# A change to a kernel

A Trainium2 kernel in raw Bass. Each change is traced through the code before it is run; then its result is given, and at the end why.

## The inputs

From the reference program:

~~~python
kernel_name = 'mk_vit_tower_cls_d1_tok_img768_r4_37ea9d'
~~~

The reference program's inputs, by name, type and shape:

~~~text
x: float32 [8, 3, 128, 128]
cls_tok: float32 [1, 1, 192]
L0_tok_patch_w: float32 [192, 3, 16, 16]
L0_tok_patch_b: float32 [192]
L0_tok_ln_g: float32 [192]
L0_tok_ln_b: float32 [192]
L0_tok_qkv_w: float32 [192, 576]
L0_tok_qkv_b: float32 [576]
L0_tok_proj_w: float32 [192, 192]
L0_tok_proj_b: float32 [192]
L0_tok_ff1_w: float32 [192, 768]
L0_tok_ff1_b: float32 [768]
L0_tok_ff2_w: float32 [768, 192]
L0_tok_ff2_b: float32 [192]
L0_attn_qkv_w: float32 [576, 192]
L0_attn_proj_w: float32 [192, 192]
L0_attn_proj_b: float32 [192]
L0_attn_rand_matrix: float32 [12, 16, 32]
L0_ffn_norm1_w: float32 [192]
L0_ffn_norm1_b: float32 [192]
L0_ffn_qkv_w: float32 [576, 192]
L0_ffn_qkv_b: float32 [576]
L0_ffn_proj_w: float32 [192, 192]
L0_ffn_proj_b: float32 [192]
L0_ffn_norm2_w: float32 [192]
L0_ffn_norm2_b: float32 [192]
L0_ffn_w_gate: float32 [192, 8]
L0_ffn_W1: float32 [8, 192, 768]
L0_ffn_b1: float32 [8, 768]
L0_ffn_W2: float32 [8, 768, 192]
L0_ffn_b2: float32 [8, 192]
~~~

## The kernel

This version passes the check below. Parts that the changes do not touch are left out, as marked.

~~~python
from contextlib import ExitStack
import numpy as np
import concourse.bass as bass
from concourse import mybir
F32 = mybir.dt.float32
F32R = mybir.dt.float32r
ALU = mybir.AluOpType
ACT = mybir.ActivationFunctionType
AXX = mybir.AxisListType.X
IMAGES = 8
PATCHES = 64
TOKENS = PATCHES + 1
D = 192
CH = 96
KC = D // CH
HEADS = 12
HD = D // HEADS
PAD = 32
HPC = 128 // PAD
HC = HEADS // HPC
HIDDEN = 768
FC = HIDDEN // 128
EXPERTS = 8
GROUPS = 2
GI = IMAGES // GROUPS
ALL = IMAGES * TOKENS
NG = GI * TOKENS
GATE_ROWS = 104
GATE_TILES = ALL // GATE_ROWS
EPS = 1e-5
DENOM_EPS = 1e-12
FEATURES = 2 * HD
SCALE = float(HD) ** -0.5
COLS96 = ["patch_b", "tok_ln_g", "tok_ln_b", "tok_ff2_b", "tok_proj_b", "perf_proj_b",
          "n1_w", "n1_b", "ffn_proj_b", "n2_w", "n2_b", "cls"]
COLS128 = [("tok_ff1_b", FC), ("tok_q_b", HC), ("tok_k_b", HC), ("tok_v_b", HC),
           ("ffn_q_b", HC), ("ffn_k_b", HC), ("ffn_v_b", HC), ("b1", EXPERTS * FC),
           ("feat_add", 1), ("feat_mul", 1)]
def build_tower(nc, dram, out):
    ctx = ExitStack()
    with ctx:
        def sem(name):
            return ctx.enter_context(nc.semaphore(name))
# ... lines 44 to 48 left out
        def place(name, shape, at, dt=F32):
            return nc.alloc_sbuf_tensor_at(name, shape, dt, offset=at)
        def own(name, shape, dt=F32):
# ... lines 52 to 58 stand in the diff
        mean_w = own("mean_w", [CH, CH])
        cols96 = own("cols96", [CH, 2 * len(COLS96)])
        cols128 = own("cols128", [128, sum(w for _, w in COLS128)])
        w_gate = own("w_gate", [CH, KC, EXPERTS])
        b2 = own("b2", [EXPERTS, D])
        proj_b_eff = own("proj_b_eff", [CH, 2, KC])
        eps_col = own("eps_col", [CH, 1])
# ... lines 66 to 75 left out
        x2 = own("x2", [CH, KC, ALL])
        xp = own("xp", [CH, KC, ALL])
        nrm = own("nrm", [CH, KC, ALL])
        at_xc = reserve(4 * KC * ALL)
        at_sq = reserve(4 * KC * ALL)
        at_z = reserve(4 * KC * ALL)
        xc = place("xc", [CH, KC, ALL], at_xc)
# ... lines 83 to 88 stand in the diff
        x1 = xp
        at_s1 = reserve(4 * (2 * KC * HIDDEN + 2 * FC * D))
# ... lines 91 to 99 left out
        wv = {"tok": tok_place("tok_wv", [CH, KC, D])}
        wo = {"tok": tok_place("tok_wo", [128, HC, D])}
        for blk in ("perf", "ffn"):
# ... lines 103 to 107 left out
        at_u = reserve(4 * 4 * FC * ALL)
        patches = place("patches", [128, FC, IMAGES * PATCHES], at_u + 4 * FC * ALL)
        patch_w = place("patch_w", [128, FC, D], at_u + 4 * 2 * FC * ALL)
        hid = place("hid", [128, FC, IMAGES * PATCHES], at_u)
        kbd = place("kbd", [128, HC, HPC, ALL], at_u + 4 * FC * ALL)
        qT = place("qT", [128, HC, ALL], at_u + 4 * 3 * FC * ALL)
        oT = place("oT", [128, HC, ALL], at_u + 4 * 3 * FC * ALL + 4 * HC * ALL)
        prob = place("prob", [TOKENS, HEADS, TOKENS], at_u)
        eprob = place("eprob", [TOKENS, HEADS, TOKENS], at_u + 3136)
        probT = place("probT", [TOKENS, HEADS, TOKENS], at_u + 6272)
# ... lines 118 to 125 stand in the diff
        rowmax = own("rowmax", [TOKENS, HEADS])
        den = own("den", [128, HC, TOKENS])
        rden = own("rden", [128, HC, TOKENS])
        lden = own("lden", [128, HC, TOKENS])
        kfeat = own("kfeat", [TOKENS, HC * 128])
        kvbd = own("kvbd", [128, HC, 128])
        w1f = own("w1f", [CH, KC, HIDDEN])
        w2f = own("w2f", [128, FC, D])
        n1, n2 = 4 * KC * HIDDEN, 4 * FC * D
        at_s = [reserve(2 * n1 + 2 * n2), at_s1]
        w1h = [place(f"w1h{s}", [CH, KC, HIDDEN], at_s[s], F32R) for s in range(2)]
        w1l = [place(f"w1l{s}", [CH, KC, HIDDEN], at_s[s] + n1, F32R) for s in range(2)]
# ... lines 138 to 145 stand in the diff
        xl = own("xl", [CH, KC, ALL], F32R)
        logit = own("logit", [GATE_ROWS, GATE_TILES, EXPERTS])
        cmp_gt = own("cmp_gt", [GATE_ROWS, GATE_TILES, EXPERTS, EXPERTS])
        cmp_eq = own("cmp_eq", [GATE_ROWS, GATE_TILES, EXPERTS, EXPERTS])
        rank = own("rank", [GATE_ROWS, GATE_TILES * EXPERTS])
        gsum = own("gsum", [GATE_ROWS, GATE_TILES])
# ... lines 152 to 166 stand in the diff
        id0_ready = sem("id0_ready")
        consts_set = sem("consts_set")
# ... lines 169 to 171 left out
        ln_var = sem("ln_var")
# ... lines 173 to 178 stand in the diff
        ff2_ready = sem("ff2_ready")
# ... lines 180 to 185 left out
        q_copied = sem("q_copied")
        x_copied = sem("x_copied")
        s_ready = sem("s_ready")
        max_ready = sem("max_ready")
        sub_done = sem("sub_done")
        exp_done = sem("exp_done")
        pt_ready = sem("pt_ready")
        pt_taken = sem("pt_taken")
        v_ready = sem("v_ready")
        v_taken = sem("v_taken")
        o_ready = sem("o_ready")
        den_ready = sem("den_ready")
        den_log = sem("den_log")
        rden_ready = sem("rden_ready")
        o_done = sem("o_done")
# ... lines 201 to 203 left out
        proj_taken = sem("proj_taken")
# ... lines 205 to 211 left out
        kv_ready = sem("kv_ready")
        kv_taken = sem("kv_taken")
        clamp_done = sem("clamp_done")
        perf_vready = sem("perf_vready")
        perf_vtaken = sem("perf_vtaken")
        perf_oready = sem("perf_oready")
        perf_den = sem("perf_den")
        perf_rden = sem("perf_rden")
        perf_odone = sem("perf_odone")
        xh_ready = sem("xh_ready")
        xl_ready = sem("xl_ready")
        gl_ready = sem("gl_ready")
        gchain = sem("gchain")
        gexp = sem("gexp")
        gt_ready = sem("gt_ready")
        gt_taken = sem("gt_taken")
# ... lines 228 to 235 left out
        e1_ready = sem("e1_ready")
        e1_gelu = sem("e1_gelu")
        gated = sem("gated")
        h_hi = sem("h_hi")
        h_lo = sem("h_lo")
        y_ready = sem("y_ready")
        base_ready = sem("base_ready")
        out_ready = sem("out_ready")
        stored = sem("stored")
        block = ctx.enter_context(nc.Block())
        def cols(g, tokens):
            return slice(g * GI * tokens, (g + 1) * GI * tokens)
        MEAN, VAR, PT0, VB, OB = (4, 5), (6, 7), 3, 5, 6
# ... lines 249 to 254 stand in the diff
                    sp.dma_start(w1f[:], dram["w1"][0]).then_inc(w1_loaded, 16)
                    sp.dma_start(w2f[:], dram["w2"][0]).then_inc(w2_loaded, 16)
            sp.wait_ge(gt_taken, 2)
            sp.dma_start(gates_dram, gates_T[:]).then_inc(g_stored, 16)
            sp.wait_ge(g_stored, 16)
            sp.dma_start(gate_b[0][:], gates_dram[0:1, :].partition_broadcast(128)).then_inc(g_loaded[0], 16)
            def next_expert(u, s, row):
                sp.wait_ge(w1_lo, u)
                sp.dma_start(w1f[:], row(dram["w1"])).then_inc(w1_loaded, 16)
                sp.wait_ge(w2_lo, u)
                sp.dma_start(w2f[:], row(dram["w2"])).then_inc(w2_loaded, 16)
# ... lines 266 to 268 left out
            sp.dma_start(gate_b[1][:], gates_dram[1:2, :].partition_broadcast(128)).then_inc(g_loaded[1], 16)
            next_expert(1, 1, lambda w: w[1])
# ... lines 271 to 279 stand in the diff
            sp.wait_ge(stored, 16 * GROUPS)
        @block.gpsimd
        def _(pool):
# ... lines 283 to 294 left out
            def lo1(s, u):
                pool.wait_ge(w1_hi, u + 1)
                nc.gpsimd.tensor_tensor(w1l[s][:], w1f[:], w1h[s][:].bitcast(F32), ALU.subtract).then_inc(w1_lo, 1)
            def lo2(s, u):
                pool.wait_ge(w2_hi, u + 1)
                nc.gpsimd.tensor_tensor(w2l[s][:], w2f[:], w2h[s][:].bitcast(F32), ALU.subtract).then_inc(w2_lo, 1)
# ... lines 301 to 303 left out
            pool.wait_ge(f_done, 2 * GROUPS * HC)
# ... lines 305 to 310 stand in the diff
                lo2(s, u)
            iteration(0, 0)
# ... lines 313 to 317 left out
        def _(act):
            def layernorm(n, T):
                for g in range(GROUPS):
                    c = cols(g, T)
                    act.wait_ge(ln_xc, GROUPS * n + g + 1)
                    if n:
                        act.wait_ge(ln_var, GROUPS * n)
                    nc.scalar.activation(sq[:, :, c], xc[:, :, c], ACT.Square).then_inc(ln_sq, 1)
                for g in range(GROUPS):
                    c = cols(g, T)
                    v = GROUPS * n + g + 1
                    act.wait_ge(ln_var, v)
                    nc.scalar.activation(rstd[:, c], ps[0:CH, VAR[g], 0:GI * T], ACT.Ln,
# ... lines 331 to 343 stand in the diff
                        t = (f * GROUPS + g) * FC + m
                        act.wait_ge(ff1_ready, t + 1)
                        nc.scalar.activation(hid[:, m, cols(g, PATCHES)], ps[:, t % 4, 0:GI * PATCHES],
                                             ACT.Gelu_apprx_tanh, bias=col("tok_ff1_b", m)).then_inc(ff1_gelu, 1)
# ... lines 348 to 354 left out
            def attention(a, T):
                def exp(b):
                    n = IMAGES * a + b
                    act.wait_ge(sub_done, n + 1)
                    act.wait_ge(pt_ready, n)
                    nc.scalar.activation(eprob[0:T, :, 0:T], prob[0:T, :, 0:T], ACT.Exp,
                                         scale=SCALE).then_inc(exp_done, 1)
                def take_v(b):
                    n = IMAGES * a + b
                    act.wait_ge(v_ready, n + 1)
                    nc.scalar.copy(vpad[0:T, :, 0:HD],
                                   ps[0:T, VB, 0:D].rearrange("p (h d) -> p h d", d=HD)).then_inc(v_taken, 1)
                def take_pt(b):
                    n = IMAGES * a + b
                    act.wait_ge(pt_ready, n + 1)
                    half = HEADS // 2
                    for j in range(2):
                        last = nc.scalar.copy(
                            probT[0:T, half * j:half * (j + 1), 0:T],
                            ps[0:T, PT0 + j, 0:half * T].rearrange("p (h t) -> p h t", t=T))
                    last.then_inc(pt_taken, 1)
                def reciprocal(b):
                    n = IMAGES * a + b
                    act.wait_ge(den_ready, n + 1)
                    nc.scalar.activation(lden[:, :, 0:T], den[:, :, 0:T], ACT.Ln).then_inc(den_log, 1)
                    act.wait_ge(den_log, n + 1)
                    nc.scalar.activation(rden[:, :, 0:T], lden[:, :, 0:T], ACT.Exp,
# ... lines 382 to 393 stand in the diff
            exp_and_log()
            act.wait_ge(loaded["cols96"], 16)
            for g in range(GROUPS):
                for m in range(KC):
                    act.wait_ge(patch_ready, 2 * g + m + 1)
                    last = nc.scalar.activation(tokx[:, m, cols(g, PATCHES)],
                                                ps[0:CH, 2 * g + m, 0:GI * PATCHES], ACT.Identity,
                                                bias=vec("patch_b", m))
# ... lines 402 to 414 left out
            for g in range(GROUPS):
                for c in range(2 * HC):
# ... lines 417 to 420 left out
                    nc.scalar.activation(flin[:, t % 2, :], ps[:, t % 4, 0:NG], ACT.Identity,
                                         scale=col("feat_mul", 0), bias=col("feat_add", 0)).then_inc(f_lin, 1)
            for g in range(GROUPS):
                for c in range(HC):
                    t = HC * g + c
# ... lines 426 to 431 stand in the diff
                act.wait_ge(perf_vready, b + 1)
# ... lines 433 to 447 stand in the diff
                act.wait_ge(w1_loaded, 16 * (u + 1))
                nc.scalar.copy(w1h[s][:], w1f[:]).then_inc(w1_hi, 1)
# ... lines 450 to 475 stand in the diff
                for g in range(GROUPS):
                    c, v = cols(g, T), GROUPS * n + g + 1
                    wait_src(g)
                    dve.wait_ge(ln_mean, v)
                    mean = ps[0:CH, MEAN[g], 0:GI * T].unsqueeze(1).to_broadcast([CH, KC, GI * T])
                    nc.vector.tensor_tensor(xc[:, :, c], src[:, :, c], mean, ALU.subtract).then_inc(ln_xc, 1)
                for g in range(GROUPS):
                    c, v = cols(g, T), GROUPS * n + g + 1
                    dve.wait_ge(ln_rstd, v)
                    dve.wait_ge(ln_xc, v)
                    r = rstd[:, c].unsqueeze(1).to_broadcast([CH, KC, GI * T])
                    nc.vector.tensor_tensor((dst or z)[:, :, c], xc[:, :, c], r, ALU.mult).then_inc(ln_z, 1)
            def take_k(a, T, bias):
                for g in range(GROUPS):
                    for c in range(HC):
                        t = (a * GROUPS + g) * HC + c
                        dve.wait_ge(k_ready, t + 1)
                        nc.vector.scalar_tensor_tensor(
                            kbd[:, c, :, cols(g, T)],
                            ps[:, 2 + t % 2, 0:GI * T].unsqueeze(1).to_broadcast([128, HPC, GI * T]),
                            col(bias, c),
                            headmask[:].unsqueeze(2).to_broadcast([128, HPC, GI * T]),
# ... lines 498 to 505 stand in the diff
                                            AXX, ALU.max).then_inc(max_ready, 1)
                    dve.wait_ge(max_ready, n + 1)
                    dve.wait_ge(exp_done, n)
                    m = rowmax[0:T, :].rearrange("p (c h) -> p c h", c=HC).unsqueeze(3).to_broadcast(
                        [T, HC, HPC, T])
# ... lines 511 to 530 stand in the diff
                        dve.wait_ge(proj_ready, 4 * p + 2 * g + m + 1)
                        fn(m, cols(g, T), ps[0:CH, 4 + 2 * g + m, 0:GI * T]).then_inc(proj_taken, 1)
            def proj_bias(i, name):
                dve.wait_ge(pbe_ready, i + 1)
                nc.vector.tensor_tensor(proj_b_eff[:, i, :], ps[0:CH, 7, 0:KC], vec(name),
                                        ALU.add).then_inc(pbe_done, 1)
# ... lines 537 to 542 stand in the diff
                last = nc.vector.tensor_scalar(pos_b[:, c, :], pos[:, c, :], vec("tok_ln_b", c), None, ALU.add)
            last.then_inc(posb_ready, 1)
            layernorm(0, PATCHES, tokx, lambda g: dve.wait_ge(tokx_ready, g + 1))
            dve.wait_ge(posb_ready, 1)
            for g in range(GROUPS):
                c = cols(g, PATCHES)
                dve.wait_ge(ln_z, g + 1)
# ... lines 550 to 576 left out
            layernorm(1, TOKENS, h, lambda g: dve.wait_ge(ff2_taken, 4 + 2 * (g + 1)), nrm)
            for g in range(GROUPS):
                for c in range(2 * HC):
                    t = 2 * HC * g + c
                    dve.wait_ge(f_lin, t + 1)
# ... lines 582 to 622 stand in the diff
                ins.then_inc(gchain, 1)
                dve.wait_ge(gchain, steps[0])
# ... lines 625 to 631 stand in the diff
            step(nc.vector.tensor_tensor(cmp_eq[:], other, own_e, ALU.is_equal))
            step(nc.vector.tensor_tensor(cmp_eq[:], cmp_eq[:],
# ... lines 634 to 644 left out
            step(nc.vector.reciprocal(gsum[:], gsum[:]))
            step(nc.vector.tensor_tensor(gates[:], gates[:],
# ... lines 647 to 663 stand in the diff
                iteration(2 * i + 1, 1, i)
# ... lines 665 to 674 left out
        def _(pe):
            def product(dst, pairs):
                for i, (lhsT, rhs) in enumerate(pairs):
                    last = nc.tensor.matmul(dst, lhsT, rhs, start=i == 0, stop=i == len(pairs) - 1)
                return last
            def layernorm(n, T, src, wait_src):
                for g in range(GROUPS):
                    wait_src(g)
                    product(ps[0:CH, MEAN[g], 0:GI * T],
                            [(mean_w[:], src[:, k, cols(g, T)]) for k in range(KC)]).then_inc(ln_mean, 1)
                for g in range(GROUPS):
                    pe.wait_ge(ln_sq, GROUPS * n + g + 1)
                    product(ps[0:CH, VAR[g], 0:GI * T],
                            [(mean_w[:], sq[:, k, cols(g, T)]) for k in range(KC)]).then_inc(ln_var, 1)
# ... lines 689 to 721 left out
            def values(b, k, T, blk, bank, taken, before, done):
                pe.wait_ge(x_copied, IMAGES * k + b + 1)
                if not (isinstance(b, int) and before + b == 0):
                    pe.wait_ge(taken, before + b)
# ... lines 726 to 776 stand in the diff
                    for m in range(KC):
                        product(ps[0:CH, 4 + 2 * g + m, 0:GI * T],
                                [(wo[blk][:, c, m * CH:(m + 1) * CH], oT[:, c, cols(g, T)])
                                 for c in range(HC)]).then_inc(proj_ready, 1)
# ... lines 781 to 792 stand in the diff
            feed_forward(0, id0, lambda g: pe.wait_ge(id0_ready, g + 1))
            have("tok_wq", "tok_wk", "tok_wv", "tok_wo", "ident", "cols128")
            queries_keys(0, "tok", PATCHES, ffo, lambda g: pe.wait_ge(ff2_taken, 2 * (g + 1)))
            value_bias("tok", "tok_v_b")
            attention(0, 0, PATCHES, "tok")
            project("tok", PATCHES, lambda g: pe.wait_ge(o_done, GI * (g + 1)))
            feed_forward(1, x1, lambda g: pe.wait_ge(proj_taken, 2 * (g + 1)))
# ... lines 800 to 856 left out
            keys_values(IMAGES - 1)
# ... lines 858 to 887 stand in the diff
                    pe.wait_ge(e1_gelu, t - 1)
# ... lines 889 to 896 left out
                last.then_inc(e1_ready, 1)
            def second_layer(u, s, m, last_expert=False):
                pe.wait_ge(h_lo, FC * u + m + 1)
                for g in range(GROUPS):
                    c = cols(g, TOKENS)
                    for o in range(KC):
# ... lines 903 to 911 stand in the diff
                pe.wait_ge(w1_lo, u + 1)
                for m in range(FC):
                    first_layer(u, s, m)
                    if m == 0:
                        pe.wait_ge(w2_lo, u)
                    second_layer(u - 1, 1 - s, m)
            pe.wait_ge(xl_ready, GROUPS)
# ... lines 919 to 924 stand in the diff
            iteration(EXPERTS - 1, 1)
            pe.wait_ge(w2_lo, EXPERTS)
            for m in range(FC):
                second_layer(EXPERTS - 1, 1, m, last_expert=True)
# ... lines 929 to 936 left out
def layout(a):
# ... lines 938 to 959 left out
    for blk, w, p in (("tok", a["L0_tok_qkv_w"], a["L0_tok_proj_w"]),
                      ("perf", a["L0_attn_qkv_w"].T, a["L0_attn_proj_w"].T),
                      ("ffn", a["L0_ffn_qkv_w"].T, a["L0_ffn_proj_w"].T)):
# ... lines 963 to 987 left out
    for blk, bias in (("tok", a["L0_tok_qkv_b"]), ("ffn", a["L0_ffn_qkv_b"])):
        for i, n in enumerate("qkv"):
            v128[f"{blk}_{n}_b"] = pad_vec(bias[i * D:(i + 1) * D])
    o["cols128"] = np.concatenate([v128[n] for n, _ in COLS128], axis=1)
# ... lines 992 to 998 stand in the diff
    o["mean_w"] = np.full((CH, CH), 1.0 / D, np.float32)
    return {k: np.ascontiguousarray(v, dtype=np.float32) for k, v in o.items()}
def kernel(**inputs):
# ... lines 1002 to 1004 left out
    arrays, dram = {}, {}
    for name, v in layout({k: np.asarray(v) for k, v in inputs.items()}).items():
        arrays[f"in_{name}"] = v
        dram[name] = nc.dram_tensor(f"in_{name}", v.shape, F32, kind="ExternalInput").ap()
# ... lines 1009 to 1012 left out
~~~

## The check

Each version is built for the chip and then run in the instruction-level simulator with its race detector on. The run must end, and the outputs must be finite and agree with the reference within bounds. A version can fail by a data race, a semaphore race, a deadlock, NaN or inf, wrong values, a read of memory that it has not written, or a refusal by the build. The simulator fills memory that was never written with NaN and refuses most reads of bytes that still belong to an earlier tile.

## Change 1, to the kernel above

~~~diff
--- before.py
+++ after.py
@@ -52,7 +52,6 @@
             return place(name, shape, reserve(4 * int(np.prod(shape[1:]))), dt)
         ident = own("ident", [128, 128])
         headmask = own("headmask", [128, HPC])
-        blockmask = own("blockmask", [128, 128])
         earlier = own("earlier", [128, EXPERTS, EXPERTS])
         pos = own("pos", [CH, KC, PATCHES])
         pos_b = own("pos_b", [CH, KC, PATCHES])
@@ -83,6 +82,7 @@
         sq = place("sq", [CH, KC, ALL], at_sq)
         z = place("z", [CH, KC, ALL], at_z)
         rstd = own("rstd", [CH, ALL])
+        rstd2 = place("rstd2", [CH, ALL], at_sq)
         tokx = place("tokx", [CH, KC, IMAGES * PATCHES], at_z)
         id0 = x2
         ffo = nrm
@@ -118,8 +118,9 @@
         fq = place("fq", [128, HC, ALL], at_u + 4 * FC * ALL)
         fk = place("fk", [128, HC, ALL], at_u + 4 * FC * ALL + 4 * HC * ALL)
         flin = place("flin", [128, 2, NG], at_u + 4 * FC * ALL + 8 * HC * ALL)
-        hh = [place(f"hh{s}", [128, FC, ALL], at_u + 4 * s * FC * ALL, F32R) for s in range(2)]
-        hl = [place(f"hl{s}", [128, FC, ALL], at_u + 4 * (2 + s) * FC * ALL, F32R) for s in range(2)]
+        hg = place("hg", [128, FC, ALL], at_u)
+        hh = place("hh", [128, FC, ALL], at_u + 4 * FC * ALL, F32R)
+        hl = place("hl", [128, FC, ALL], at_u + 4 * 2 * FC * ALL, F32R)
         q_img = own("q_img", [128, HC, TOKENS])
         x_img = own("x_img", [CH, KC, TOKENS])
         vpad = own("vpad", [TOKENS, HEADS, PAD])
@@ -138,8 +139,7 @@
         w2h = [place(f"w2h{s}", [128, FC, D], at_s[s] + 2 * n1, F32R) for s in range(2)]
         w2l = [place(f"w2l{s}", [128, FC, D], at_s[s] + 2 * n1 + n2, F32R) for s in range(2)]
         gate_b = [own(f"gate_b{s}", [128, ALL]) for s in range(2)]
-        hg = place("hg", [128, ALL], at_xc)
-        gh = place("gh", [128, ALL], at_xc + 4 * ALL)
+        gh = place("gh", [128, ALL], at_xc)
         gates_T = place("gates_T", [EXPERTS, ALL], at_sq)
         outbuf = z
         xh = own("xh", [CH, KC, ALL], F32R)
@@ -152,15 +152,17 @@
         gates = own("gates", [GATE_ROWS, GATE_TILES, EXPERTS])
         ps = ctx.enter_context(nc.psum_tensor("ps", [128, 8, 512], F32))
         gates_dram = nc.dram_tensor("gates_by_expert", [EXPERTS, ALL], F32, kind="Internal").ap()
-        loads = [("patches", patches), ("patch_w", patch_w), ("cols96", cols96), ("mean_w", mean_w),
+        PS = FC // 2
+        loads = [("cols96", cols96), ("mean_w", mean_w),
                  ("pos", pos), ("ff1_w", ff1_w), ("cols128", cols128), ("ff2_w", ff2_w),
                  ("tok_wq", wq["tok"]), ("tok_wk", wk["tok"]), ("headmask", headmask), ("ident", ident),
                  ("tok_wv", wv["tok"]), ("tok_wo", wo["tok"]),
                  ("perf_wq", wq["perf"]), ("perf_wk", wk["perf"]), ("rand_w", rand_w),
-                 ("perf_wv", wv["perf"]), ("blockmask", blockmask), ("perf_wo", wo["perf"]),
+                 ("perf_wv", wv["perf"]), ("perf_wo", wo["perf"]),
                  ("ffn_wq", wq["ffn"]), ("ffn_wk", wk["ffn"]), ("ffn_wv", wv["ffn"]),
                  ("ffn_wo", wo["ffn"]), ("w_gate", w_gate), ("earlier", earlier), ("b2", b2)]
         loaded = {name: sem(f"loaded_{name}") for name, _ in loads}
+        loaded |= {f"{name}{i}": sem(f"loaded_{name}{i}") for name in ("patch_w", "patches") for i in range(PS)}
         patch_ready = sem("patch_ready")
         tokx_ready = sem("tokx_ready")
         posb_ready = sem("posb_ready")
@@ -173,6 +175,11 @@
         ln_log = sem("ln_log")
         ln_rstd = sem("ln_rstd")
         ln_z = sem("ln_z")
+        twice_half = sem("twice_half")
+        twice_var = sem("twice_var")
+        twice_log = sem("twice_log")
+        twice_rstd = sem("twice_rstd")
+        twice_z = sem("twice_z")
         aff = sem("aff")
         ff1_ready = sem("ff1_ready")
         ff1_gelu = sem("ff1_gelu")
@@ -249,6 +256,10 @@
         KLB, PVB, KVB, POB = 0, 1, 2, 3
         @block.sync
         def _(sp):
+            for i in range(PS):
+                k = slice(2 * i, 2 * i + 2)
+                sp.dma_start(patch_w[:, k], dram["patch_w"][:, k]).then_inc(loaded[f"patch_w{i}"], 16)
+                sp.dma_start(patches[:, k], dram["patches"][:, k]).then_inc(loaded[f"patches{i}"], 16)
             for name, dst in loads:
                 sp.dma_start(dst[:], dram[name]).then_inc(loaded[name], 16)
                 if name == "tok_wo":
@@ -271,9 +282,9 @@
             with sp.Fori(0, (EXPERTS - 2) // 2) as i:
                 for s in range(2):
                     u = 2 * i + (2 + s)
+                    next_expert(u, s, lambda w: w[bass.ds(u, 1)].rearrange("o p k n -> (o p) k n"))
                     sp.wait_ge(gated, FC * (u - 1))
                     next_gates(u, s)
-                    next_expert(u, s, lambda w: w[bass.ds(u, 1)].rearrange("o p k n -> (o p) k n"))
             for g in range(GROUPS):
                 sp.wait_ge(out_ready, g + 1)
                 sp.dma_start(out[:, :, cols(g, TOKENS)], outbuf[:, :, cols(g, TOKENS)]).then_inc(stored, 16)
@@ -305,6 +316,11 @@
             copies(TOKENS, fk, nrm, kl_ready, perf_vready, 0)
             pool.wait_ge(q_taken, 2 * GROUPS * HC)
             copies(TOKENS, qT, nrm, s_ready, v_ready, IMAGES)
+            for g in range(GROUPS):
+                c = cols(g, TOKENS)
+                pool.wait_ge(xh_ready, g + 1)
+                nc.gpsimd.tensor_tensor(xl[:, :, c], nrm[:, :, c], xh[:, :, c].bitcast(F32),
+                                        ALU.subtract).then_inc(xl_ready, 1)
             def iteration(u, s, last=False):
                 if not last:
                     lo1(1 - s, u + 1)
@@ -331,13 +347,13 @@
                                          bias=eps_col[:, 0:1]).then_inc(ln_log, 1)
                     act.wait_ge(ln_log, v)
                     nc.scalar.activation(rstd[:, c], rstd[:, c], ACT.Exp, scale=-0.5).then_inc(ln_rstd, 1)
-            def affine(n, i, w, b):
-                for g in range(GROUPS):
-                    act.wait_ge(ln_z, GROUPS * n + g + 1)
+            def affine(ready, before, w, b, dst, done):
+                for g in range(GROUPS):
+                    act.wait_ge(ready, before + g + 1)
                     for c in range(KC):
-                        last = nc.scalar.activation(nrm[:, c, cols(g, TOKENS)], z[:, c, cols(g, TOKENS)],
+                        last = nc.scalar.activation(dst[:, c, cols(g, TOKENS)], z[:, c, cols(g, TOKENS)],
                                                     ACT.Identity, scale=vec(w, c), bias=vec(b, c))
-                    last.then_inc(aff, 1)
+                    last.then_inc(done, 1)
             def gelus(f):
                 for g in range(GROUPS):
                     for m in range(FC):
@@ -382,12 +398,12 @@
                                          scale=-1.0).then_inc(rden_ready, 1)
                 exp(0)
                 take_v(0)
-                with act.Fori(0, IMAGES - 1) as b:
+                take_pt(0)
+                with act.Fori(1, IMAGES) as b:
+                    exp(b)
+                    reciprocal(b - 1)
+                    take_v(b)
                     take_pt(b)
-                    exp(b + 1)
-                    reciprocal(b)
-                    take_v(b + 1)
-                take_pt(IMAGES - 1)
                 reciprocal(IMAGES - 1)
             def exp_and_log():
                 nc.scalar.preload_act_table_set("natural_log_exp_and_others")
@@ -426,6 +442,14 @@
                     act.wait_ge(qf_ready, t + 1)
                     nc.scalar.activation(qT[:, c, cols(g, TOKENS)], ps[:, 4 + t % 2, 0:NG],
                                          ACT.Exp).then_inc(qf_done, 1)
+            def take_kv(b):
+                act.wait_ge(kv_ready, b + 1)
+                for j in range(HPC):
+                    r = slice(PAD * j, PAD * (j + 1))
+                    last = nc.scalar.activation(
+                        kvbd[r, :, r], ps[r, KVB, 0:HC * 128].rearrange("p (c n) -> p c n", c=HC)[:, :, r],
+                        ACT.Copy, scale=1.0 / FEATURES)
+                last.then_inc(kv_taken, 1)
             def key_features(b):
                 act.wait_ge(kl_ready, b + 1)
                 nc.scalar.activation(kfeat[:], ps[0:TOKENS, KLB, 0:HC * 128], ACT.Exp).then_inc(kf_done, 1)
@@ -433,15 +457,24 @@
                 nc.scalar.copy(vpad[:, :, 0:HD],
                                ps[0:TOKENS, PVB, 0:D].rearrange("p (h d) -> p h d", d=HD)
                                ).then_inc(perf_vtaken, 1)
-            with act.Fori(0, IMAGES) as b:
-                key_features(b)
+            key_features(0)
+            with act.Fori(0, IMAGES - 1) as b:
+                take_kv(b)
+                key_features(b + 1)
+            take_kv(IMAGES - 1)
             layernorm(2, TOKENS)
-            layernorm(3, TOKENS)
-            affine(3, 0, "n1_w", "n1_b")
+            for g in range(GROUPS):
+                c = cols(g, TOKENS)
+                act.wait_ge(twice_var, g + 1)
+                nc.scalar.activation(rstd2[:, c], rstd2[:, c], ACT.Ln, bias=eps_col[:, 0:1]).then_inc(twice_log, 1)
+                act.wait_ge(twice_log, g + 1)
+                nc.scalar.activation(rstd2[:, c], rstd2[:, c], ACT.Exp, scale=-0.5).then_inc(twice_rstd, 1)
+            affine(twice_z, 0, "n1_w", "n1_b", nrm, aff)
             take_q(1, TOKENS, "ffn_q_b")
             attention(1, TOKENS)
-            layernorm(4, TOKENS)
-            affine(4, 1, "n2_w", "n2_b")
+            layernorm(3, TOKENS)
+            affine(ln_z, 3 * GROUPS, "n2_w", "n2_b", nrm, aff)
+            affine(ln_z, 3 * GROUPS, "n2_w", "n2_b", xh, xh_ready)
             act.wait_ge(gchain, 8)
             nc.scalar.activation(gates[:], logit[:], ACT.Exp).then_inc(gexp, 1)
             def hi1(s, u):
@@ -450,26 +483,33 @@
             def hi2(s, u):
                 act.wait_ge(w2_loaded, 16 * (u + 1))
                 nc.scalar.copy(w2h[s][:], w2f[:]).then_inc(w2_hi, 1)
-            def iteration(u, s, last=False):
+            def rounded(u, m):
+                t = FC * u + m
+                act.wait_ge(gated, t + 1)
+                nc.scalar.copy(hh[:, m, :], gh[:]).then_inc(h_hi, 1)
+            def gelu(u, m):
+                t = FC * u + m
+                act.wait_ge(e1_ready, t + 1)
+                p = 2 * (m % 2)
+                first = sum(w for _, w in COLS128[:7])
+                nc.scalar.activation(hg[:, m, :].rearrange("p (g t) -> p g t", g=GROUPS), ps[:, p:p + 2, 0:NG],
+                                     ACT.Gelu, bias=cols128[:, bass.ds(first + t, 1)]).then_inc(e1_gelu, 1)
+            def iteration(u, s, first=False, last=False):
                 for m in range(FC):
-                    t = FC * u + m
-                    act.wait_ge(e1_ready, t + 1)
-                    p = 2 * (m % 2)
-                    i = sum(w for _, w in COLS128[:7])
-                    act_b = cols128[:, bass.ds(i + t, 1)]
-                    nc.scalar.activation(hg[:].rearrange("p (g t) -> p g t", g=GROUPS), ps[:, p:p + 2, 0:NG],
-                                         ACT.Gelu, bias=act_b).then_inc(e1_gelu, 1)
-                    act.wait_ge(gated, t + 1)
-                    nc.scalar.copy(hh[s][:, m, :], gh[:]).then_inc(h_hi, 1)
+                    if not first:
+                        rounded(u - 1, m)
+                    gelu(u, m)
                     if m == 1 and not last:
                         hi1(1 - s, u + 1)
                     if m == 3:
                         hi2(s, u)
-            iteration(0, 0)
+            iteration(0, 0, first=True)
             with act.Fori(0, (EXPERTS - 2) // 2) as i:
                 iteration(2 * i + 1, 1)
                 iteration(2 * i + 2, 0)
             iteration(EXPERTS - 1, 1, last=True)
+            for m in range(FC):
+                rounded(EXPERTS - 1, m)
         @block.vector
         def _(dve):
             def layernorm(n, T, src, wait_src, dst=None):
@@ -498,8 +538,8 @@
                             ALU.add, ALU.mult).then_inc(k_taken, 1)
             shuffle = [HD + i % HD for i in range(PAD)]
             def attention(a, T):
-                def centre(b):
-                    n = IMAGES * a + b
+                first = IMAGES * a
+                def centre(n):
                     dve.wait_ge(s_ready, n + 1)
                     sc = ps[0:T, 0:HC, 0:HPC * T].rearrange("p c (h t) -> p c h t", t=T)
                     nc.vector.tensor_reduce(rowmax[0:T, :].rearrange("p (c h) -> p c h", c=HC), sc,
@@ -511,20 +551,21 @@
                     nc.vector.tensor_tensor(
                         prob[0:T, :, 0:T].rearrange("p (c h) t -> p c h t", c=HC), sc, m,
                         ALU.subtract).then_inc(sub_done, 1)
-                def normalise(b):
-                    n = IMAGES * a + b
-                    dve.wait_ge(consts_set, 2)
-                    dve.wait_ge(o_ready, n + 1)
+                def normalise(n1):
+                    dve.wait_ge(consts_set, 3)
+                    dve.wait_ge(o_ready, n1)
                     o = ps[:, OB, 0:HC * T].rearrange("p (c t) -> p c t", t=T)
                     nc.vector.stream_shuffle(den[:, :, 0:T], o, shuffle).then_inc(den_ready, 1)
-                    dve.wait_ge(rden_ready, n + 1)
-                    nc.vector.tensor_tensor(oT[:, :, bass.ds(b * T, T)], o, rden[:, :, 0:T],
+                    dve.wait_ge(rden_ready, n1)
+                    nc.vector.tensor_tensor(oT[:, :, bass.ds((n1 - first - 1) * T, T)], o, rden[:, :, 0:T],
                                             ALU.mult).then_inc(o_done, 1)
-                centre(0)
-                with dve.Fori(0, IMAGES - 1) as b:
-                    centre(b + 1)
-                    normalise(b)
-                normalise(IMAGES - 1)
+                centre(first)
+                centre(first + 1)
+                with dve.Fori(first + 1, first + IMAGES - 1) as n:
+                    centre(n + 1)
+                    normalise(n)
+                normalise(first + IMAGES - 1)
+                normalise(first + IMAGES)
             def take_proj(p, T, fn):
                 for g in range(GROUPS):
                     for m in range(KC):
@@ -537,6 +578,7 @@
                 dve.wait_ge(pbe_done, i + 1)
             nc.vector.memset(vpad[:], 1.0).then_inc(consts_set, 1)
             nc.vector.memset(eps_col[:], EPS).then_inc(consts_set, 1)
+            nc.vector.memset(kvbd[:], 0.0).then_inc(consts_set, 1)
             dve.wait_ge(loaded["pos"], 16)
             dve.wait_ge(loaded["cols96"], 16)
             for c in range(KC):
@@ -582,41 +624,41 @@
                     dst = fq if c < HC else fk
                     nc.vector.tensor_tensor(dst[:, c % HC, cols(g, TOKENS)], flin[:, t % 2, :],
                                             ps[:, t % 4, 0:NG], ALU.mult).then_inc(f_done, 1)
-            dve.wait_ge(loaded["blockmask"], 16)
-            with dve.Fori(0, IMAGES) as b:
-                dve.wait_ge(kv_ready, b + 1)
-                nc.vector.tensor_tensor(
-                    kvbd[:], ps[:, KVB, 0:HC * 128].rearrange("p (c n) -> p c n", c=HC),
-                    blockmask[:].unsqueeze(1).to_broadcast([128, HC, 128]), ALU.mult).then_inc(kv_taken, 1)
-                dve.wait_ge(consts_set, 2)
-                dve.wait_ge(perf_oready, b + 1)
+            with dve.Fori(1, IMAGES + 1) as n:
+                dve.wait_ge(consts_set, 3)
+                dve.wait_ge(perf_oready, n)
                 o = ps[:, POB, 0:HC * TOKENS].rearrange("p (c t) -> p c t", t=TOKENS)
                 nc.vector.stream_shuffle(den[:], o, shuffle).then_inc(perf_den, 1)
-                dve.wait_ge(perf_den, b + 1)
+                dve.wait_ge(perf_den, n)
                 nc.vector.tensor_scalar(rden[:], den[:], DENOM_EPS, None, ALU.max).then_inc(clamp_done, 1)
-                dve.wait_ge(clamp_done, b + 1)
+                dve.wait_ge(clamp_done, n)
                 nc.vector.reciprocal(lden[:], rden[:]).then_inc(perf_rden, 1)
-                dve.wait_ge(perf_rden, b + 1)
-                nc.vector.tensor_tensor(oT[:, :, bass.ds(b * TOKENS, TOKENS)], o, lden[:],
+                dve.wait_ge(perf_rden, n)
+                nc.vector.tensor_tensor(oT[:, :, bass.ds((n - 1) * TOKENS, TOKENS)], o, lden[:],
                                         ALU.mult).then_inc(perf_odone, 1)
             take_proj(1, TOKENS, lambda m, c, p: nc.vector.scalar_tensor_tensor(
                 h[:, m, c], p, vec("perf_proj_b", m), h[:, m, c], ALU.add, ALU.add))
             layernorm(2, TOKENS, h, lambda g: dve.wait_ge(proj_taken, 4 + 2 * (g + 1)), x2)
-            layernorm(3, TOKENS, x2, lambda g: dve.wait_ge(ln_z, 4 + g + 1))
+            for g in range(GROUPS):
+                c = cols(g, TOKENS)
+                nc.vector.tensor_tensor(rstd2[:, c], ps[0:CH, VAR[g], 0:NG], rstd[:, c], ALU.mult
+                                        ).then_inc(twice_half, 1)
+                dve.wait_ge(twice_half, g + 1)
+                nc.vector.tensor_tensor(rstd2[:, c], rstd2[:, c], rstd[:, c], ALU.mult).then_inc(twice_var, 1)
+            for g in range(GROUPS):
+                c = cols(g, TOKENS)
+                dve.wait_ge(twice_rstd, g + 1)
+                dve.wait_ge(ln_z, 2 * GROUPS + g + 1)
+                nc.vector.tensor_tensor(z[:, :, c], x2[:, :, c],
+                                        rstd2[:, c].unsqueeze(1).to_broadcast([CH, KC, NG]),
+                                        ALU.mult).then_inc(twice_z, 1)
             take_k(1, TOKENS, "ffn_k_b")
             proj_bias(1, "ffn_proj_b")
             attention(1, TOKENS)
             take_proj(2, TOKENS, lambda m, c, p: nc.vector.scalar_tensor_tensor(
                 xp[:, m, c], p, proj_b_eff[:, 1, m:m + 1], x2[:, m, c], ALU.add, ALU.add))
-            layernorm(4, TOKENS, xp, lambda g: dve.wait_ge(proj_taken, 8 + 2 * (g + 1)))
+            layernorm(3, TOKENS, xp, lambda g: dve.wait_ge(proj_taken, 8 + 2 * (g + 1)))
             nc.vector.tensor_tensor(h[:], h[:], xp[:], ALU.add).then_inc(base_ready, 1)
-            for g in range(GROUPS):
-                c = cols(g, TOKENS)
-                dve.wait_ge(aff, GROUPS + g + 1)
-                nc.vector.tensor_copy(xh[:, :, c], nrm[:, :, c]).then_inc(xh_ready, 1)
-                dve.wait_ge(xh_ready, g + 1)
-                nc.vector.tensor_tensor(xl[:, :, c], nrm[:, :, c], xh[:, :, c].bitcast(F32),
-                                        ALU.subtract).then_inc(xl_ready, 1)
             steps = [0]
             def step(ins):
                 steps[0] += 1
@@ -625,7 +667,7 @@
             TT, EE = GATE_TILES, EXPERTS
             dve.wait_ge(gl_ready, 1)
             dve.wait_ge(loaded["earlier"], 16)
-            step(nc.vector.tensor_copy(logit[:], ps[0:GATE_ROWS, 0, 0:TT * EE].rearrange("p (t e) -> p t e", e=EE)))
+            step(nc.vector.tensor_copy(logit[:], ps[0:GATE_ROWS, 4, 0:TT * EE].rearrange("p (t e) -> p t e", e=EE)))
             other = logit[:].unsqueeze(2).to_broadcast([GATE_ROWS, TT, EE, EE])
             own_e = logit[:].unsqueeze(3).to_broadcast([GATE_ROWS, TT, EE, EE])
             step(nc.vector.tensor_tensor(cmp_gt[:], other, own_e, ALU.is_gt))
@@ -647,17 +689,18 @@
                                          gsum[:].unsqueeze(2).to_broadcast([GATE_ROWS, TT, EE]), ALU.mult))
             dve.wait_ge(gt_ready, 1)
             n = 4 * GATE_ROWS
-            nc.vector.tensor_copy(gates_T[:, 0:n], ps[0:EE, 2, 0:n]).then_inc(gt_taken, 1)
-            nc.vector.tensor_copy(gates_T[:, n:ALL], ps[0:EE, 3, 0:GATE_ROWS]).then_inc(gt_taken, 1)
+            nc.vector.tensor_copy(gates_T[:, 0:n], ps[0:EE, 5, 0:n]).then_inc(gt_taken, 1)
+            nc.vector.tensor_copy(gates_T[:, n:ALL], ps[0:EE, 6, 0:GATE_ROWS]).then_inc(gt_taken, 1)
             def iteration(u, s, turn):
                 dve.wait_ge(g_loaded[s], 16 * (turn + 1))
                 for m in range(FC):
                     t = FC * u + m
                     dve.wait_ge(e1_gelu, t + 1)
-                    dve.wait_ge(h_lo, t)
-                    nc.vector.tensor_tensor(gh[:], hg[:], gate_b[s][:], ALU.mult).then_inc(gated, 1)
+                    if not (isinstance(t, int) and t == 0):
+                        dve.wait_ge(h_lo, t)
+                    nc.vector.tensor_tensor(gh[:], hg[:, m, :], gate_b[s][:], ALU.mult).then_inc(gated, 1)
                     dve.wait_ge(h_hi, t + 1)
-                    nc.vector.tensor_tensor(hl[s][:, m, :], gh[:], hh[s][:, m, :].bitcast(F32),
+                    nc.vector.tensor_tensor(hl[:, m, :], gh[:], hh[:, m, :].bitcast(F32),
                                             ALU.subtract).then_inc(h_lo, 1)
             iteration(0, 0, 0)
             with dve.Fori(0, (EXPERTS - 2) // 2) as i:
@@ -726,51 +769,62 @@
                 product(ps[0:T, bank, 0:D],
                         [(x_img[:, c, 0:T], wv[blk][:, c, :]) for c in range(KC)]).then_inc(done, 1)
             def attention(a, k, T, blk):
-                def scores(b):
-                    n = IMAGES * a + b
-                    pe.wait_ge(q_copied, IMAGES * k + b + 1)
-                    pe.wait_ge(sub_done, n)
+                first = IMAGES * a
+                def scores(n):
+                    pe.wait_ge(q_copied, n + IMAGES * (k - a) + 1)
+                    if not (isinstance(n, int) and n == 0):
+                        pe.wait_ge(sub_done, n)
                     for c in range(HC):
                         last = nc.tensor.matmul(
                             ps[0:T, c, 0:HPC * T].rearrange("p (h t) -> p h t", t=T),
-                            q_img[:, c, 0:T], kbd[:, c, :, bass.ds(b * T, T)], start=True, stop=True)
+                            q_img[:, c, 0:T], kbd[:, c, :, bass.ds((n - first) * T, T)], start=True, stop=True)
                     last.then_inc(s_ready, 1)
-                def transposes(b):
-                    n = IMAGES * a + b
+                def vals(n):
+                    pe.wait_ge(x_copied, n + IMAGES * (k - a) + 1)
+                    if not (isinstance(n, int) and n == 0):
+                        pe.wait_ge(v_taken, n)
+                    product(ps[0:T, VB, 0:D],
+                            [(x_img[:, c, 0:T], wv[blk][:, c, :]) for c in range(KC)]).then_inc(v_ready, 1)
+                def transposes(n):
                     have("ident")
                     pe.wait_ge(exp_done, n + 1)
+                    if not (isinstance(n, int) and n == 0):
+                        pe.wait_ge(pt_taken, n)
                     for i in range(HEADS):
                         j, o = divmod(i, HEADS // 2)
                         last = nc.tensor.transpose(ps[0:T, PT0 + j, o * T:(o + 1) * T], eprob[0:T, i, 0:T],
                                                    ident[0:T, 0:T])
                     last.then_inc(pt_ready, 1)
-                def weigh(b):
-                    n = IMAGES * a + b
+                def output_free(n1):
+                    if not (isinstance(n1, int) and n1 == 1):
+                        pe.wait_ge(o_done, n1 - 1)
+                def weigh(n1):
                     pe.wait_ge(consts_set, 1)
-                    pe.wait_ge(pt_taken, n + 1)
-                    pe.wait_ge(v_taken, n + 1)
-                    if not (isinstance(n, int) and n == 0):
-                        pe.wait_ge(o_done, n)
+                    pe.wait_ge(pt_taken, n1)
+                    pe.wait_ge(v_taken, n1)
                     for i in range(HEADS):
                         c, j = divmod(i, HPC)
                         last = nc.tensor.matmul(ps[PAD * j:PAD * (j + 1), OB, c * T:(c + 1) * T],
                                                 vpad[0:T, i, :], probT[0:T, i, 0:T], start=True, stop=True)
                     last.then_inc(o_ready, 1)
-                def vals(b):
-                    values(b, k, T, blk, VB, v_taken, IMAGES * a, v_ready)
+                def step(n, last=False):
+                    if not last:
+                        scores(n + 1)
+                    output_free(n)
+                    vals(n)
+                    weigh(n)
+                    transposes(n)
                 pe.wait_ge(k_taken, GROUPS * HC * (a + 1))
-                def step(b):
-                    scores(b + 1)
-                    transposes(b)
-                    weigh(b)
-                    vals(b + 1)
-                scores(0)
-                vals(0)
-                step(0)
-                with pe.Fori(1, IMAGES - 1) as b:
-                    step(b)
-                transposes(IMAGES - 1)
-                weigh(IMAGES - 1)
+                scores(first)
+                scores(first + 1)
+                vals(first)
+                transposes(first)
+                step(first + 1)
+                with pe.Fori(first + 2, first + IMAGES - 1) as n:
+                    step(n)
+                step(first + IMAGES - 1, last=True)
+                output_free(first + IMAGES)
+                weigh(first + IMAGES)
             def project(blk, T, wait_src):
                 for g in range(GROUPS):
                     wait_src(g)
@@ -781,12 +835,16 @@
             def have(*names):
                 for name in names:
                     pe.wait_ge(loaded[name], 16)
-            have("patches", "patch_w")
-            for g in range(GROUPS):
-                for m in range(KC):
-                    product(ps[0:CH, 2 * g + m, 0:GI * PATCHES],
-                            [(patch_w[:, k, m * CH:(m + 1) * CH], patches[:, k, cols(g, PATCHES)])
-                             for k in range(FC)]).then_inc(patch_ready, 1)
+            for k in range(FC):
+                if k % 2 == 0:
+                    have(f"patch_w{k // 2}", f"patches{k // 2}")
+                for g in range(GROUPS):
+                    for m in range(KC):
+                        last = nc.tensor.matmul(ps[0:CH, 2 * g + m, 0:GI * PATCHES],
+                                                patch_w[:, k, m * CH:(m + 1) * CH],
+                                                patches[:, k, cols(g, PATCHES)], start=k == 0, stop=k == FC - 1)
+                        if k == FC - 1:
+                            last.then_inc(patch_ready, 1)
             have("mean_w")
             layernorm(0, PATCHES, tokx, lambda g: pe.wait_ge(tokx_ready, g + 1))
             have("ff1_w", "ff2_w")
@@ -858,30 +916,31 @@
             perf_out(IMAGES - 1)
             project("perf", TOKENS, lambda g: pe.wait_ge(perf_odone, GI * (g + 1)))
             layernorm(2, TOKENS, h, lambda g: pe.wait_ge(proj_taken, 4 + 2 * (g + 1)))
-            layernorm(3, TOKENS, x2, lambda g: pe.wait_ge(ln_z, 4 + g + 1))
             have("ffn_wq", "ffn_wk", "ffn_wv", "ffn_wo", "w_gate", "b2")
             queries_keys(1, "ffn", TOKENS, nrm, lambda g: pe.wait_ge(aff, g + 1))
             value_bias("ffn", "ffn_v_b")
             attention(1, 2, TOKENS, "ffn")
             project("ffn", TOKENS, lambda g: pe.wait_ge(o_done, IMAGES + GI * (g + 1)))
-            layernorm(4, TOKENS, xp, lambda g: pe.wait_ge(proj_taken, 8 + 2 * (g + 1)))
+            layernorm(3, TOKENS, xp, lambda g: pe.wait_ge(proj_taken, 8 + 2 * (g + 1)))
             pe.wait_ge(aff, 2 * GROUPS)
             for t in range(GATE_TILES):
-                last = product(ps[0:GATE_ROWS, 0, t * EXPERTS:(t + 1) * EXPERTS],
+                last = product(ps[0:GATE_ROWS, 4, t * EXPERTS:(t + 1) * EXPERTS],
                                [(nrm[:, k, t * GATE_ROWS:(t + 1) * GATE_ROWS], w_gate[:, k, :])
                                 for k in range(KC)])
             last.then_inc(gl_ready, 1)
-            pe.wait_ge(gchain, 13)
-            for t in range(GATE_TILES):
-                bank, o = (2, t * GATE_ROWS) if t < 4 else (3, 0)
-                last = nc.tensor.transpose(ps[0:EXPERTS, bank, o:o + GATE_ROWS], gates[:, t, :],
-                                           ident[0:GATE_ROWS, 0:GATE_ROWS])
-            last.then_inc(gt_ready, 1)
-            pe.wait_ge(gt_taken, 2)
-            for g in range(GROUPS):
-                for m in range(KC):
-                    nc.tensor.matmul(ps[0:CH, 4 + 2 * g + m, 0:NG], b2[:, m * CH:(m + 1) * CH],
-                                     gates_T[:, cols(g, TOKENS)], start=True, stop=False)
+            def gates_by_expert():
+                pe.wait_ge(gchain, 13)
+                for t in range(GATE_TILES):
+                    bank, o = (5, t * GATE_ROWS) if t < 4 else (6, 0)
+                    last = nc.tensor.transpose(ps[0:EXPERTS, bank, o:o + GATE_ROWS], gates[:, t, :],
+                                               ident[0:GATE_ROWS, 0:GATE_ROWS])
+                last.then_inc(gt_ready, 1)
+            def second_biases():
+                pe.wait_ge(gt_taken, 2)
+                for g in range(GROUPS):
+                    for m in range(KC):
+                        nc.tensor.matmul(ps[0:CH, 4 + 2 * g + m, 0:NG], b2[:, m * CH:(m + 1) * CH],
+                                         gates_T[:, cols(g, TOKENS)], start=True, stop=False)
             def first_layer(u, s, m):
                 t = FC * u + m
                 if not (isinstance(t, int) and t < 2):
@@ -903,9 +962,9 @@
                         w = slice(o * CH, (o + 1) * CH)
                         dst = ps[0:CH, 4 + 2 * g + o, 0:NG]
                         end = last_expert and m == FC - 1
-                        nc.tensor.matmul(dst, w2h[s][:, m, w], hh[s][:, m, c], start=False, stop=False)
-                        nc.tensor.matmul(dst, w2h[s][:, m, w], hl[s][:, m, c], start=False, stop=False)
-                        last = nc.tensor.matmul(dst, w2l[s][:, m, w], hh[s][:, m, c], start=False, stop=end)
+                        nc.tensor.matmul(dst, w2h[s][:, m, w], hh[:, m, c], start=False, stop=False)
+                        nc.tensor.matmul(dst, w2h[s][:, m, w], hl[:, m, c], start=False, stop=False)
+                        last = nc.tensor.matmul(dst, w2l[s][:, m, w], hh[:, m, c], start=False, stop=end)
                         if end:
                             last.then_inc(y_ready, 1)
             def iteration(u, s, last=False):
@@ -919,6 +978,9 @@
             pe.wait_ge(w1_lo, 1)
             for m in range(FC):
                 first_layer(0, 0, m)
+                if m == 3:
+                    gates_by_expert()
+            second_biases()
             with pe.Fori(0, (EXPERTS - 2) // 2) as i:
                 iteration(2 * i + 1, 1)
                 iteration(2 * i + 2, 0)
@@ -992,7 +1054,6 @@
     head = np.arange(128) // PAD
     o["ident"] = np.eye(128, dtype=np.float32)
     o["headmask"] = (head[:, None] == np.arange(HPC)[None, :]).astype(np.float32)
-    o["blockmask"] = (head[:, None] == head[None, :]).astype(np.float32) / FEATURES
     e = np.arange(EXPERTS)
     o["earlier"] = np.broadcast_to((e[None, :] < e[:, None]).astype(np.float32), (128, EXPERTS, EXPERTS))
     o["pos"] = rows(positions().T, CH)
~~~

### Trace

1. The diff, in order.
- `blockmask` (128x128) goes: buffer, load and layout entry.
- `rstd2` is placed at `at_sq`.
- `hg` becomes [128, FC, ALL] at `at_u`; `hh` and `hl` become single buffers at +4\*FC\*ALL and +8\*FC\*ALL. `gh` moves to `at_xc`.
- Patch loads are split in three, with semaphores `patch_w0..2` and `patches0..2`.
- Semaphores `twice_*` are new.
- SP: `next_expert` now comes before `next_gates`.
- Pool: takes over `xl`.
- ACT: `affine` generalised and also writes `xh`; attention reordered; `take_kv` moved here; `rounded` delayed by one expert.
- DVE: attention reordered by count; `kvbd` memset; the second layernorm replaced by the `twice` steps; logits read from bank 4, gate transposes from 5 and 6.
- PE: attention reordered; patch product k-outer; `layernorm(3)` on `x2` gone; gate transposes inside expert 0.

2. Patch load. `have(f"patch_w{k // 2}", f"patches{k // 2}")` at k = 0, 2, 4 covers slices 0:2, 2:4, 4:6, and FC = 6. Four accumulation groups lie in four banks 2g+m = 0..3, each with one `start`, so no group clears another. `patch_ready` is incremented in the order g, m at k = 5, as ACT counts it. Closed.

3. Attention, a = 0. PE runs scores(0), scores(1) (waits `sub_done` 1), vals(0), transposes(0), then step(1): scores(2), vals(1), weigh(1), transposes(1).
- ACT runs exp(0), take_v(0), take_pt(0), then exp(1), reciprocal(0), take_v(1), take_pt(1).
- DVE runs centre(0), centre(1), then centre(2), normalise(1).
- centre(2) needs `s_ready` 3 from scores(2) and `exp_done` 2 from exp(1), both ahead of any wait on normalise(1). No cycle.
- Could take_v(1) overwrite `vpad` while weigh(1) reads it? reciprocal(0) stands before it and waits `den_ready` 1, which follows `o_ready` 1. Ordered.
- take_pt(1) waits `pt_ready` 2, issued after weigh(1) on PE, whose matmuls complete in program order.
- Middle, n = 4: weigh(4) follows `o_done` 3; vals(4) follows `v_taken` 4; transposes(4) follows `pt_taken` 4.
- End: PE steps 1..7 then weigh(8), eight in all; scores reach 7; normalise covers 1..8.
- For a = 1, first = 8, `x_copied` wants 8 + 8 + 1 = 17, as `values` wanted with k = 2.
Balanced.

4. Performer. `take_kv` writes the four 32x32 diagonal blocks with scale 1/32, which is what the mask did; off-diagonal bytes come from `memset(kvbd[:], 0.0)`, ordered by `consts_set` 3 through the first attention. take_kv(b) needs key_features(b), already run. The body of `perf_out`, with its bank-3 waits, is left out, so whether it waits `perf_odone` directly cannot be settled here.

5. `twice`. Does `rstd2` overwrite `sq` while PE reads it? DVE's `layernorm(2)` has waited `ln_rstd` for both groups, which follows both VAR products. `ps[0:CH, VAR[g]]` still holds the variance, since PE's next step waits `aff`. The value v\*r\*r is the variance of `x2`, whose mean is zero. `z` is written after `twice_rstd`. `affine(ln_z, 3 * GROUPS, ...)` wants 7 and 8 of four layernorms with two groups each. Closed, counts and values both.

6. `xh`, `xl`. ACT writes `nrm` first, then `xh` with `xh_ready`; Pool waits it and writes `xl`; PE waits `xl_ready` 2. Pool touches only SBUF. Closed.

7. Gates. Can expert 0 hang? ACT at m = 1 waits `w1_loaded` 32; SP issues that only after `gt_taken` 2; that needs `gates_by_expert`, after first_layer(0, 3), which waits `e1_gelu` 2. gelu(0,0) and gelu(0,1) precede `hi1`, so the count is reached. Banks 4, 5, 6 are free of the layernorm readers by then, and `second_biases` follows `gt_taken` 2. No hang.

8. Single `hh`: is the old content read before `rounded` overwrites it? PE's iteration(u) is, per m, `first_layer(u, s, m)` then `second_layer(u - 1, 1 - s, m)`. ACT's is `rounded(u - 1, m)` then `gelu(u, m)`, and gelu waits `e1_ready` FC\*u+m+1.
- Middle, u = 3, m = 0: rounded(2,0) overwrites `hh[:, 0]`, last read by second_layer(1,0). ACT has passed gelu(2,5), so first_layer(2,5) is complete, which PE issued after second_layer(1,4). Ordered.
- u = 3, m = 5: rounded(2,5) follows gelu(3,4), hence first_layer(3,4), which comes after second_layer(1,5). Ordered.
- `hg[:, m]` is reused by gelu(u,m) after rounded(u-1,m) waited `gated`. Ordered. `gh` is reused after DVE's own `h_lo` t, which follows `h_hi`. Ordered.

9. The tail. After iteration(7), ACT runs `for m in range(FC): rounded(EXPERTS - 1, m)` with no gelu between.
- rounded(7,0..4): ACT has passed gelu(7,5), `e1_ready` 48. PE issued first_layer(7,5) after second_layer(6,4), so reads of slices 0..4 are complete.
- rounded(7,5) writes `hh[:, 5, :]`. Its earlier reader, second_layer(6,5), stands on PE after first_layer(7,5), beyond what `e1_ready` 48 proves.
- Its only wait is `gated` 48. DVE's product for t = 47 waits `e1_gelu` 48 and `h_lo` 47. `h_lo` 47 needs `h_hi` 47, from ACT. None comes from PE after first_layer(7,5).
- hi2(7) waits `w2_loaded`, whose loads rest on `w2_lo` from Pool; it runs at m = 3, earlier still. `y_ready` is incremented only by the last expert's last m.
- So second_layer(6,5), reading `hh[:, 5]` for g = 0, 1 and `hl[:, 5]`, has no edge to ACT's write of `hh[:, 5]` or DVE's later write of `hl[:, 5]`. Before the change these were `hh[0]` against `hh[1]`. As the Trainium skill's architecture overview states, engines run independently and are ordered only through semaphores.
- In time, five rounds on ACT and DVE separate the two, so values would probably be right; the ordering is nevertheless absent on every schedule.

10. SP order: next_expert(u) waits `w1_lo` u and `w2_lo` u, which follow hi1 and hi2 of expert u-1. hi2(u-1) runs at m = 3 of iteration(u-1), after rounded(u-2,3), which needs the gates of u-2, already loaded. No hang.

11. Weighing: attention, the folded layernorm and the gate move close. The missing edge at rounded(7,5) is present regardless of timing and lies on printed lines; the `perf_out` bank is a further open point. The forecast is a data race on the last slice of `hh`.

Verdict before the run: it fails with a data race (chance of passing: 20 in 100).

### Result

The version failed with a data race.

~~~text
RaceCondition: Single-core race (core 0)
WRITE(hh_99) without proper synchronization with prior op READ(hh_99) which is PE instruction #1923, but this WRITE is only synchronized with PE instructions through #1917.
Prior Instruction I-2897 :  PE Matmult out=[dt.float32@ps_set+2560:[[4096, 96], [1, 260]]] in=[dt.float32r@hh_99_set+2600:[[3120, 128], [1, 260]], dt.float32r@w2l0_118_set+1056:[[1152, 128], [1, 96]]] start_tensor_calc=False stop_tensor_calc=False tile_size=(128, 128) tile_position=(0, 0) 
Current Instruction I-896 : ACT TensorCopy wait:S[gated]>=48 out=[dt.float32r@hh_99_set+2600:[[3120, 128], [1, 520]]] in=[dt.float32@gh_122_set:[[520, 128], [1, 520]]]  update:S[h_hi]++1
~~~

## Trying a fix

Step 9 already found this fault. ACT's write at I-896, waiting only for `gated` 48, is `rounded(7,5)`: +2600 is slice 5 of `hh`. PE read #1923 is in `second_layer(6,5)`, beyond the covered #1917. A PE completion signal after that layer must precede the write.

~~~diff
--- before.py
+++ after.py
@@ -242,4 +242,5 @@
         w2_lo = sem("w2_lo")
         e1_ready = sem("e1_ready")
+        hh_read = sem("hh_read")
         e1_gelu = sem("e1_gelu")
         gated = sem("gated")
@@ -510,4 +511,6 @@
             iteration(EXPERTS - 1, 1, last=True)
             for m in range(FC):
+                if m == FC - 1:
+                    act.wait_ge(hh_read, 1)
                 rounded(EXPERTS - 1, m)
         @block.vector
@@ -968,4 +971,6 @@
                         if end:
                             last.then_inc(y_ready, 1)
+                if isinstance(u, int) and u == EXPERTS - 2 and m == FC - 1:
+                    last.then_inc(hh_read, 1)
             def iteration(u, s, last=False):
                 pe.wait_ge(w1_lo, u + 1)
~~~

The last matmul of `second_layer(6,5)` now raises `hh_read`, and `rounded(7,5)` waits for it. DVE's write of `hl[:, 5]` follows through `h_hi` 48. PE needs only `h_lo` 42 there, which ACT and DVE supply before the new wait, so no cycle forms. Symbolic experts in the loop raise nothing, so the count is exactly one. The remaining risk is a hidden value error or the left-out `perf_out` lines, though the run got past the performer. Chance of passing: 88 in 100.

The patched version passed the check.

The pass confirms that the added edge removes the reported race, and no further one shows; the patched version was not run on a chip. It cures the fault, giving up only the overlap of the last rounding with `second_layer(6,5)`. Ahead of `second_layer(6,5)` on PE stands `first_layer(7,5)`, which waits for `e1_gelu` 46; `gelu(7,3)` supplies that before the new wait, so it forms no cycle either.

## Why change 1 failed

The rule is that of the Trainium skill's architecture overview: engines run independently and only semaphores order them. Before the change the two experts' parity kept these lines apart: expert 7 wrote `hh[1]` and `hl[1]` while PE read expert 6's `hh[0]` and `hl[0]`. A chip has no order here in the failing version either, so `hh` could be overwritten before it is read; not run.

The trace in hindsight. The forecast of the trace was right. Step 9 decided it, and its remark that the old code had `hh[0]` against `hh[1]` holds, since expert 6 uses s=0 and expert 7 uses s=1. Step 4 left open the waits of `perf_out`, on left-out lines; the patched version touches nothing there and passes, so the checker finds no race in it. The remark that values would probably be right is not run. Step 9's second race, on `hl[:, 5]`, is absent from the patched version, where it is ordered through `h_hi`.

To carry over. When a double buffer across loop turns becomes a single one and its writer is delayed by a turn, check the drained tail after the loop: the wait that proved the old reads complete may belong to a step the tail no longer runs.
